# A change to a kernel

A Trainium2 kernel in Tile. Each change is traced through the code before it is run; then its result is given, and at the end why.

## The inputs

From the reference program:

~~~python
kernel_name = 'mk_gnn_preln_d1_gnn_r8_fca230'
_drawn_inputs = setup_inputs
def setup_inputs(seed: int=0):
    np.random.seed(seed)
    _w = jnp.asarray
    def _rec_inputs():
        import jax
        import jax.numpy as jnp
        _gk = jax.random.key(seed)
        x = -0.000202 + 1 * jax.random.normal(jax.random.fold_in(_gk, 1), (6250, 64), jnp.float32)
        _s = jax.random.randint(jax.random.fold_in(_gk, 2), (100000,), 0, 6250, jnp.int32)
        _d = jax.random.randint(jax.random.fold_in(_gk, 3), (100000,), 0, 6250, jnp.int32)
        _loop = jnp.arange(6250, dtype=jnp.int32)
        src = jnp.concatenate([_s, _d, _loop])
        dst = jnp.concatenate([_d, _s, _loop])
        _o = jnp.argsort(dst, stable=True)
        src = src[_o]
        dst = dst[_o]
        edge_attr_64 = -5.16925e-05 + 1.00005 * jax.random.normal(jax.random.fold_in(_gk, 11), (206250, 64), jnp.float32)
        return (x, src, dst, edge_attr_64)
    x, src, dst, edge_attr_64 = _rec_inputs()
    def _L0_gnn_setup():
        import jax, jax.numpy as jnp
        import numpy as np
        N_NODES = 12500
        N_EDGES = 200000
        D = 64
        key = jax.random.key(seed)
        ks = jax.random.split(key, 7)
        x = jax.random.normal(ks[0], (N_NODES, D), dtype=jnp.float32)
        edge_index = jax.random.randint(ks[1], (2, N_EDGES), 0, N_NODES, dtype=jnp.int64)
        edge_attr = jax.random.normal(ks[2], (N_EDGES, D), dtype=jnp.float32)
        s = 1.0 / np.sqrt(D)
        W1 = jax.random.normal(ks[3], (D, D), dtype=jnp.float32) * s
        b1 = jnp.zeros((D,), dtype=jnp.float32)
        W2 = jax.random.normal(ks[4], (D, D), dtype=jnp.float32) * s
        b2 = jnp.zeros((D,), dtype=jnp.float32)
        return {'x': x, 'edge_index': edge_index, 'edge_attr': edge_attr, 'W1': W1, 'b1': b1, 'W2': W2, 'b2': b2}
    _L0_gnn_all = _L0_gnn_setup()
    _L0_gnn_in = {k: v for k, v in _L0_gnn_all.items() if k in ('W1', 'b1', 'W2', 'b2')}
    del _L0_gnn_all
    return {'x': x, 'src': src, 'dst': dst, 'edge_attr_64': edge_attr_64, 'L0_gnn_W1': _L0_gnn_in['W1'], 'L0_gnn_b1': _L0_gnn_in['b1'], 'L0_gnn_W2': _L0_gnn_in['W2'], 'L0_gnn_b2': _L0_gnn_in['b2']}
def setup_inputs(seed=0):
    import zlib
    import numpy as np
    out = dict(_drawn_inputs(seed))
    spreads = {'L0_gnn_b1': (0.0, 0.8), 'L0_gnn_b2': (0.0, 0.8)}
    factors = {}
    for name, (base, spread) in spreads.items():
        noise = np.random.default_rng([zlib.crc32(name.encode()), seed]).standard_normal(out[name].shape)
        drawn = base * np.exp(spread * noise) if base else spread * noise
        out[name] = jnp.asarray(drawn.astype(out[name].dtype))
    for name, factor in factors.items():
        out[name] = (out[name] * factor).astype(out[name].dtype)
    return out
~~~

## The kernel

This version passes the check below.

~~~python
from contextlib import ExitStack
import concourse.bass as bass
import concourse.tile as tile
from concourse import mybir
from concourse.bass import ds
from concourse.masks import make_identity
from concourse._compat import with_exitstack
F32 = mybir.dt.float32
I32 = mybir.dt.int32
I16 = mybir.dt.int16
BF16 = mybir.dt.bfloat16
F16 = mybir.dt.float16
AF = mybir.ActivationFunctionType
ALU = mybir.AluOpType
AX = mybir.AxisListType
DVE = mybir.EngineType.DVE
N, E, D = 6250, 206250, 64
P = 128
G = 8
GE = P * G
NG = E // GE
TE = E - NG * GE
TP, TG = 71, 6
assert TP * TG == TE
TJ = 3
TD = TJ * P - (TE - P)
C = NG * G
CT = TJ + 1
W = 48
WB = 512
R = 4
NB = N // (P * R)
TN = N - NB * P * R
XC = 3
EPS = 1e-5
LOOK = 9
AHEAD = 6
LAG = 2
AB = 4
SB, BB, BN = 10, 5, 125
KB = SB * BB
PART = BB * BN
EVEN, ODD = 4, 2
T = EVEN + ODD
K0, K1 = 2, NG // 2
KS = K1 - K0
ROUND = 1.5 * 2 ** 23
BIAS = 4096
RV = 16
RAW = 4
READY = [min(NG, -(-E * P * R * (c + 1) // (N * GE)) + 1) for c in range(NB)]
@with_exitstack
def kernel_body(
    ctx: ExitStack,
    tc: tile.TileContext,
    x: bass.AP,
    src_main: bass.AP,
    src_tail: bass.AP,
    dst_main: bass.AP,
    dst_tail: bass.AP,
    edge_attr: bass.AP,
    w1: bass.AP,
    b1: bass.AP,
    w2: bass.AP,
    b2: bass.AP,
    out: bass.AP,
):
    nc = tc.nc
    ctx.enter_context(tc.manual_schedule())
    const = ctx.enter_context(tc.tile_pool(name="const", bufs=1))
    edge = ctx.enter_context(tc.tile_pool(name="edge", bufs=LOOK))
    work = ctx.enter_context(tc.tile_pool(name="work", bufs=2))
    dram = ctx.enter_context(tc.tile_pool(name="dram", bufs=1, space=bass.MemoryType.DRAM))
    psum = ctx.enter_context(tc.tile_pool(name="psum", bufs=2, space=bass.MemoryType.PSUM))
    src_sb = const.tile([P, C + CT], I32, name="src_sb")
    dst_sb = const.tile([P, C + CT], I32, name="dst_sb")
    nc.sync.dma_start(out=src_sb[:, :RAW * G], in_=src_main[:, :RAW * G])
    ln_stack = ExitStack()
    lnp = ln_stack.enter_context(tc.tile_pool(name="ln", bufs=2))
    x_sb = lnp.tile([P, NB + 1, R, D], F32, name="x_sb", bufs=1)
    for c in range(0, NB, XC):
        nc.sync.dma_start(
            out=x_sb[:, c:c + XC].rearrange("p b r d -> p b (r d)"),
            in_=x[c * P * R:(c + XC) * P * R, :].rearrange("(b p r) d -> p b (r d)", p=P, r=R),
        )
    nc.sync.dma_start(out=x_sb[:TN, NB, 0, :], in_=x[NB * P * R:, :])
    nc.scalar.dma_start(out=src_sb[:, RAW * G:C], in_=src_main[:, RAW * G:])
    nc.scalar.dma_start(out=dst_sb[:, :C], in_=dst_main)
    eps_sb = const.tile([P, 1], F32, name="eps_sb")
    nc.vector.memset(eps_sb, EPS)
    warm = const.tile([P, 1], F32, name="warm")
    nc.scalar.activation(warm, eps_sb, AF.Sqrt)
    for t_sb, tail in ((src_sb, src_tail), (dst_sb, dst_tail)):
        flat = tail.rearrange("p j -> (p j)")
        nc.scalar.dma_start(out=t_sb[:, C:C + TJ], in_=flat[:TJ * P].rearrange("(p j) -> p j", j=TJ))
        nc.scalar.dma_start(out=t_sb[:, C + TJ:], in_=flat[TE - P:].rearrange("(p j) -> p j", j=1))
    w1_sb = const.tile([D, D], F32, name="w1_sb")
    w2_sb = const.tile([D, D], F32, name="w2_sb")
    b1_sb = const.tile([D, 1], F32, name="b1_sb")
    b2_sb = const.tile([P, D], F32, name="b2_sb")
    nc.scalar.dma_start(out=w1_sb, in_=w1)
    nc.scalar.dma_start(out=w2_sb, in_=w2)
    nc.scalar.dma_start(out=b1_sb, in_=b1.rearrange("(d o) -> d o", o=1))
    nc.scalar.dma_start(out=b2_sb, in_=b2.rearrange("(o d) -> o d", o=1).to_broadcast([P, D]))
    ident = lnp.tile([P, P], F32, name="ident", bufs=1)
    make_identity(nc, ident)
    slots = const.tile([P, WB], F32, name="slots")
    nc.gpsimd.iota(slots, pattern=[[1, WB]], base=1, channel_multiplier=0,
                   allow_small_or_imprecise_dtypes=True)
    ones = const.tile([P, P], F32, name="ones")
    nc.vector.memset(ones, 1.0)
    wslots = psum.tile([P, P], F32, name="wslots", bufs=1)
    nc.vector.tensor_copy(wslots, slots[:, :P])
    ident_b = const.tile([P, P], BF16, name="ident_b")
    nc.vector.tensor_copy(ident_b, ident)
    ones_b = lnp.tile([P, P], BF16, name="ones_b", bufs=1)
    nc.vector.memset(ones_b, 1.0)
    upper = lnp.tile([P, P], BF16, name="upper", bufs=1)
    nc.gpsimd.affine_select(out=upper, in_=ones_b, compare_op=ALU.is_gt, fill=0.0, base=0,
                            pattern=[[1, P]], channel_multiplier=-1)
    ids = const.tile([P, SB], F32, name="ids")
    nc.gpsimd.iota(ids, pattern=[[P, SB]], base=BIAS, channel_multiplier=1,
                   allow_small_or_imprecise_dtypes=True)
    hp = const.tile([P, KB, 3, D], BF16, name="hp")
    nc.vector.memset(hp[:, KB - 1], 0.0)
    h_rows = dram.tile([N, D], F32, name="h_rows")
    z = const.tile([D, N + W], F32, name="z")
    nc.vector.memset(z[:, N:], 0.0)
    def attr_load(ea, g):
        if g < NG:
            nc.sync.dma_start(out=ea.rearrange("p j d -> p (j d)"),
                              in_=edge_attr[g * GE:(g + 1) * GE, :].rearrange("(p j) d -> p (j d)", j=G))
        else:
            nc.sync.dma_start(out=ea[:, :TJ].rearrange("p j d -> p (j d)"),
                              in_=edge_attr[C * P:(C + TJ) * P, :].rearrange("(p j) d -> p (j d)", j=TJ))
            nc.sync.dma_start(out=ea[:, TJ, :], in_=edge_attr[E - P:, :])
    def gather(xg, idx, n, rows):
        for j in range(n):
            nc.gpsimd.indirect_dma_start(
                out=xg[:, j, :], out_offset=None, in_=rows[:, :],
                in_offset=bass.IndirectOffsetOnAxis(ap=idx[:, j:j + 1], axis=0))
    def pool_cols(g):
        if g == NG:
            return CT
        return G - (ODD if g % 2 else EVEN) if K0 <= g // 2 < K1 else G
    def load(g):
        ea = edge.tile([P, G, D], F32, name="ea")
        attr_load(ea, g)
        xg = edge.tile([P, G, D], F32, name="xg")
        gather(xg, src_sb[:, cols_of(g)], pool_cols(g), x if g < RAW else h_rows)
        return ea, xg
    def cols_of(g):
        return slice(g * G, g * G + (G if g < NG else CT))
    loaded = [load(g) for g in range(RAW)]
    def ln_head(c):
        xv, p, n = ((x_sb[:, c:c + XC].rearrange("p b r d -> p (b r) d"), P, XC * R) if c < NB
                    else (x_sb[:TN, NB, 0:1, :], TN, 1))
        s = lnp.tile([P, XC * R], F32, name="ln_s")
        nc.vector.tensor_reduce(s[:p, :n], xv, AX.X, ALU.add)
        nc.vector.tensor_scalar_mul(s[:p, :n], s[:p, :n], 1.0 / D)
        xc = lnp.tile([P, XC * R, D], F32, name="ln_xc")
        nc.vector.tensor_tensor(xc[:p, :n], xv, s[:p, :n].unsqueeze(2).to_broadcast([p, n, D]), ALU.subtract)
        sq = lnp.tile([P, XC * R, D], F32, name="ln_sq")
        nc.scalar.activation(sq[:p, :n], xc[:p, :n], AF.Square)
        return c, xc, sq, p, n
    def ln_rows(c, xc, sq, p, n):
        v = lnp.tile([P, XC * R], F32, name="ln_v")
        nc.vector.tensor_reduce(v[:p, :n], sq[:p, :n], AX.X, ALU.add)
        nc.scalar.activation(v[:p, :n], v[:p, :n], AF.Sqrt, bias=eps_sb[:p], scale=1.0 / D)
        nc.vector.reciprocal(v[:p, :n], v[:p, :n])
        h = lnp.tile([P, XC * R, D], F32, name="ln_h", bufs=3)
        nc.vector.scalar_tensor_tensor(h[:p, :n], xc[:p, :n], 0.0,
                                       v[:p, :n].unsqueeze(2).to_broadcast([p, n, D]),
                                       op0=ALU.max, op1=ALU.mult)
        if c < NB:
            nc.sync.dma_start(
                out=h_rows[c * P * R:(c + XC) * P * R, :].rearrange("(b p r) d -> p b (r d)", p=P, r=R),
                in_=h.rearrange("p (b r) d -> p b (r d)", r=R),
            )
        else:
            nc.sync.dma_start(out=h_rows[NB * P * R:, :], in_=h[:TN, 0, :])
        return c, h
    def ln_turn(c, h):
        for b in range(XC if c < NB else 1):
            pt = psum.tile([D, R, P], F32, name="rows", bufs=2)
            n0 = (c + b) * P * R
            if c < NB:
                for r in range(R):
                    nc.tensor.transpose(pt[:, r, :], h[:, b * R + r, :], ident)
                nc.scalar.copy(z[:, n0:n0 + P * R].rearrange("d (p r) -> d r p", r=R), pt)
            else:
                nc.tensor.transpose(pt[:, 0, :TN], h[:TN, 0, :], ident[:TN, :TN])
                nc.scalar.copy(z[:, n0:N], pt[:, 0, :TN])
    part = const.tile([P, KS, T], BF16, name="part")
    node = const.tile([P, KS, T], F16, name="node")
    nodes_of = const.tile([P, BB], F32, name="nodes_of")
    nc.gpsimd.iota(nodes_of, pattern=[[P, BB]], base=1, channel_multiplier=1, allow_small_or_imprecise_dtypes=True)
    place = const.tile([P, KS, T], F32, name="place")
    spot_rows = dram.tile([KS * T, P], BF16, name="spot_rows")
    of_part = const.tile([P, SB], BF16, name="of_part")
    nc.gpsimd.iota(of_part, pattern=[[1, SB]], base=0, channel_multiplier=0, allow_small_or_imprecise_dtypes=True)
    fits = const.tile([P, KS, T], F32, name="fits")
    def of_sets(t_sb, even):
        v = t_sb[:, K0 * 2 * G:K1 * 2 * G].rearrange("p (k j) -> p k j", j=2 * G)
        return v[:, :, G - EVEN:G] if even else v[:, :, 2 * G - ODD:]
    def whole(out, a, by):
        nc.vector.tensor_scalar(out, a, 1.0 / by, 0.5 / by - 0.5, op0=ALU.mult, op1=ALU.add)
        nc.vector.tensor_scalar(out, out, ROUND, ROUND, op0=ALU.add, op1=ALU.subtract)
    def ranks(pool):
        src_f = pool.tile([P, KS, T], F32, name="src_f")
        nc.vector.tensor_copy(src_f[:, :, :EVEN], of_sets(src_sb, True))
        nc.vector.tensor_copy(src_f[:, :, EVEN:], of_sets(src_sb, False))
        pt = pool.tile([P, KS, T], F32, name="pt")
        whole(pt, src_f, PART)
        nc.vector.scalar_tensor_tensor(src_f, pt, float(-PART), src_f, op0=ALU.mult, op1=ALU.add)
        yield
        mine = pool.tile([P, SB, KS, T], BF16, name="mine")
        for m in range(SB):
            nc.vector.tensor_scalar(mine[:, m], pt, float(m), None, op0=ALU.is_equal)
        yield
        block = pool.tile([P, KS, T], F32, name="block")
        whole(block, src_f, BN)
        nc.vector.scalar_tensor_tensor(src_f, block, float(P - BN), src_f, op0=ALU.mult, op1=ALU.add)
        nc.vector.tensor_scalar(node, src_f, 1.0, None, op0=ALU.add)
        nc.vector.tensor_copy(part, pt)
        yield
        where = pool.tile([P, KS, T], F32, name="where")
        for m in range(SB):
            for k in (0, KS // 2):
                ks = slice(k, k + KS // 2)
                before = psum.tile([P, KS // 2, T], F32, name="pick", bufs=2)
                nc.tensor.matmul(before, upper, mine[:, m, ks], start=True, stop=False)
                for d in range(1, T):
                    nc.tensor.matmul(before[:, :, d:], ones_b, mine[:, m, ks, :T - d], start=False, stop=(d == T - 1))
                if m == 0:
                    nc.vector.tensor_tensor(where[:, ks], before, mine[:, m, ks], ALU.mult)
                else:
                    here = pool.tile([P, KS // 2, T], F32, name="here", bufs=2)
                    nc.vector.scalar_tensor_tensor(here, before, float(m * P), mine[:, m, ks], op0=ALU.add, op1=ALU.mult)
                    nc.vector.tensor_tensor(where[:, ks], where[:, ks], here, ALU.add)
            if m >= 2:
                yield
        nc.vector.scalar_tensor_tensor(place, pt, float(-P), where, op0=ALU.mult, op1=ALU.add)
        nc.vector.tensor_scalar(fits, place, float(P), None, op0=ALU.is_lt)
        nc.vector.scalar_tensor_tensor(place, place, 1.0, fits, op0=ALU.add, op1=ALU.mult)
    def combine(xg, ea, n):
        nc.vector.tensor_tensor(xg[:, :n], xg[:, :n], ea[:, :n], ALU.add)
        msg = work.tile([P, G, D], F32, name="msg", bufs=3)
        nc.scalar.activation(msg[:, :n], xg[:, :n], AF.Relu)
        return msg
    left = const.tile([P, C + CT], I16, name="left")
    flag = const.tile([1, 1], I32, name="flag")
    def find_left():
        nc.vector.tensor_scalar(left, slot, 1.0, None, op0=ALU.is_lt)
        nc.vector.scalar_tensor_tensor(left, slot, float(W), left, op0=ALU.is_gt, op1=ALU.add)
        nc.vector.scalar_tensor_tensor(left, dst_sb, 1.0, left, op0=ALU.add, op1=ALU.mult)
        nc.vector.memset(left[:TD, C + TJ:], 0.0)
        most = const.tile([P, 1], F32, name="most")
        nc.vector.tensor_reduce(most, left, AX.X, ALU.max)
        pf = psum.tile([P, R * D], F32, name="rows", bufs=2)
        nc.tensor.matmul(pf[0:1, 0:1], most, ones[:, 0:1], start=True, stop=True)
        done = const.tile([1, NG + 1], F32, name="done")
        for c in range(-1, NB):
            to = READY[c + 1] + 1 if c + 1 < NB else NG + 1
            fr = READY[c] + 1 if c >= 0 else 0
            if fr < to:
                nc.vector.memset(done[:, fr:to], float(P * R * (c + 1)))
        nc.vector.tensor_tensor(done, base, done, ALU.is_lt)
        late = const.tile([1, 1], F32, name="late")
        nc.vector.tensor_reduce(late, done, AX.X, ALU.max)
        nc.vector.tensor_tensor(flag, late, pf[0:1, 0:1], ALU.add)
    starts = {}
    def window_start(g):
        if g % RV == 0:
            n = min(RV, NG + 1 - g)
            _, vals = nc.values_load_multi_w_load_instructions(
                dst_sb[0:1, g * G:(g + n - 1) * G + 1:G], engines=(DVE,), min_val=0, max_val=N - 1,
                skip_runtime_bounds_check_because="dst holds numbers of nodes")
            for k, v in enumerate(vals):
                starts[g + k] = v
        return starts.pop(g)
    holds, masks, backs, sources, spots, found, picked, halves = {}, {}, {}, {}, {}, {}, {}, {}
    def hold(k):
        oh = hot.tile([P, T, P], F16, name="holds")
        nc.vector.tensor_tensor(oh, place[:, k - K0].unsqueeze(2).to_broadcast([P, T, P]),
                                wslots.unsqueeze(1).to_broadcast([P, T, P]), ALU.is_equal)
        holds[k] = oh
    def mask(k):
        at = hot.tile([P, T, SB], F16, name="at", bufs=1)
        nc.vector.tensor_tensor(at, part[:, k - K0].unsqueeze(2).to_broadcast([P, T, SB]),
                                of_part.unsqueeze(1).to_broadcast([P, T, SB]), ALU.is_equal)
        mk = hot.tile([P, T, SB], F16, name="mask")
        nc.vector.tensor_tensor(mk, at, node[:, k - K0].unsqueeze(2).to_broadcast([P, T, SB]), ALU.mult)
        masks[k] = mk
    def source(k):
        oh, mk = holds.pop(k), masks.pop(k)
        ps = psum.tile([SB, P], F32, name="rows", bufs=2)
        for t in range(T):
            nc.tensor.matmul(ps, mk[:, t, :], oh[:, t, :], start=(t == 0), stop=(t == T - 1))
        col = hot.tile([SB, P], I16, name="source")
        nc.scalar.copy(col, ps)
        line = dram.tile([SB, P], I16, name="source_row", bufs=3)
        nc.sync.dma_start(out=line, in_=col)
        sources[k] = hot.tile([P, SB * P], I16, name="sources")
        nc.sync.dma_start(out=sources[k], in_=line.rearrange("(o m) s -> o (m s)", o=1).to_broadcast([P, SB * P]))
    def spot(k):
        spots[k] = hot.tile([P, T * P], BF16, name="spots")
        nc.sync.dma_start(out=spots[k], in_=spot_rows[(k - K0) * T:(k - K0 + 1) * T, :]
                          .rearrange("(o t) s -> o (t s)", o=1).to_broadcast([P, T * P]))
    def find(k):
        row = sources.pop(k)
        found[k] = hot.tile([P, BB, SB, P], BF16, name="found")
        for b in range(BB):
            nc.vector.tensor_scalar(found[k][:BN, b].rearrange("p m s -> p (m s)"), row[:BN], nodes_of[:BN, b:b + 1], None,
                                    op0=ALU.is_equal)
    def back(k):
        row = spots.pop(k).bitcast(I16)
        backs[k] = hot.tile([P, SB, T, P], BF16, name="backs")
        for m in range(SB):
            nc.vector.tensor_scalar(backs[k][:, m].rearrange("p t s -> p (t s)"), row, ids[:, m:m + 1], None,
                                    op0=ALU.is_equal)
    def slots_of(k, m, n):
        ps = psum.tile([P, 2, 3 * D], F32, name="rows", bufs=2)
        for i in range(n):
            for b in range(BB):
                nc.tensor.matmul(ps[:, i], found[k][:BN, b, m + i, :],
                                 hp[:BN, (m + i) * BB + b].rearrange("p t d -> p (t d)"),
                                 start=(b == 0), stop=(b == BB - 1))
        if m == 0:
            picked[k] = hot.tile([P, SB, 3 * D], BF16, name="picked")
        halves[k, m] = ps[:, :n]
    def slots_out(k, m, n):
        nc.scalar.copy(picked[k][:, m:m + n], halves.pop((k, m)))
    def room(g):
        m = pool_cols(g) if g < NG else G
        _, _, ea, pks = taken[g]
        for i in range(0, G - m, 2):
            n = min(2, G - m - i)
            pk = psum.tile([P, 2, 4, D], F32, name="pick", bufs=2)
            nc.scalar.copy(pk[:, :n, 3], ea[:, m + i:m + i + n])
            pks.append((pk, i, n))
    def pick(g):
        k, t0 = g // 2, EVEN if g % 2 else 0
        for pk, i, n in taken[g][3]:
            for u in range(n):
                for m in range(SB):
                    nc.tensor.matmul(pk[:, u, :3].rearrange("p t d -> p (t d)"), backs[k][:, m, t0 + i + u, :],
                                     picked[k][:, m], start=(m == 0), stop=(m == SB - 1))
    def norm_edges(xg):
        s = work.tile([P, G], F32, name="raw_s")
        nc.vector.tensor_reduce(s, xg, AX.X, ALU.add)
        nc.vector.tensor_scalar_mul(s, s, 1.0 / D)
        nc.vector.tensor_tensor(xg, xg, s.unsqueeze(2).to_broadcast([P, G, D]), ALU.subtract)
        sq = work.tile([P, G, D], F32, name="msg", bufs=3)
        nc.scalar.activation(sq, xg, AF.Square)
        next(steps, None)
        v = work.tile([P, G], F32, name="raw_v")
        nc.vector.tensor_reduce(v, sq, AX.X, ALU.add)
        nc.scalar.activation(v, v, AF.Sqrt, bias=eps_sb, scale=1.0 / D)
        next(steps, None)
        nc.vector.reciprocal(v, v)
        nc.vector.scalar_tensor_tensor(xg, xg, 0.0, v.unsqueeze(2).to_broadcast([P, G, D]),
                                       op0=ALU.max, op1=ALU.mult)
    aggs, hots, taken, msgs, banks = {}, {}, {}, {}, []
    def sum_into_z(g):
        at = window_start(g)
        nc.vector.tensor_tensor(z[:, ds(at, W)], z[:, ds(at, W)], aggs.pop(g), ALU.add)
    def one_hot(g):
        n = G if g < NG else CT
        oh = work.tile([P, G, W], F32, name="oh")
        nc.vector.tensor_tensor(
            oh[:, :n], slot[:, cols_of(g)].unsqueeze(2).to_broadcast([P, n, W]),
            wslots[:, :W].unsqueeze(1).to_broadcast([P, n, W]), ALU.is_equal)
        hots[g] = oh
    def enter(g):
        if g <= NG and g not in taken:
            ea, xg = loaded[g] if g < RAW else load(g)
            taken[g] = [None, xg, ea, []]
    def take(g):
        if g <= NG:
            enter(g)
            n = pool_cols(g)
            full = psum.tile([P, G, D], F32, name="full", bufs=2)
            nc.scalar.copy(full[:, :n], taken[g][2][:, :n])
            taken[g][0] = full
    def messages(g):
        n, m = (G, pool_cols(g)) if g < NG else (CT, CT)
        full, xg, _, pks = taken.pop(g)
        if g < RAW:
            norm_edges(xg)
        nc.vector.tensor_tensor(full[:, :m], full[:, :m], xg[:, :m], ALU.add)
        for pk, i, c in pks:
            nc.vector.tensor_reduce(full[:, m + i:m + i + c], pk[:, :c].rearrange("p j t d -> p j d t"),
                                    AX.X, ALU.add)
        msg = work.tile([P, G, D], F32, name="msg", bufs=3)
        nc.scalar.activation(msg[:, :n], full[:, :n], AF.Relu)
        msgs[g] = msg
    def window_sum(g):
        n, oh, msg = G if g < NG else CT, hots.pop(g), msgs.pop(g)
        if g % AB == 0:
            banks.append(psum.tile([D, AB, W], F32, name="agg", bufs=1))
        pa = banks[-1][:, g % AB]
        for j in range(n):
            nc.tensor.matmul(pa, msg[:, j, :], oh[:, j, :], start=(j == 0), stop=(j == n - 1))
        aggs[g] = pa
    def hidden(c):
        n0 = c * P * R
        p, r = (P, R) if c < NB else (TN, 1)
        p1 = psum.tile([D, P * R], F32, name="rows", bufs=2)
        nc.tensor.matmul(p1[:, :p * r], w1_sb, z[:, n0:n0 + p * r], start=True, stop=True)
        xb = work.tile([P, R, D], F32, name="xb")
        nc.sync.dma_start(out=xb[:p, :r].rearrange("p r d -> p (r d)"),
                          in_=x[n0:n0 + p * r, :].rearrange("(p r) d -> p (r d)", r=r))
        h1 = work.tile([D, R, P], F32, name="h1")
        nc.scalar.activation(h1[:, :r, :p], p1[:, :p * r].rearrange("d (p r) -> d r p", r=r), AF.Relu, bias=b1_sb)
        return h1, xb
    def result(c, h1, xb):
        n0 = c * P * R
        p, r = (P, R) if c < NB else (TN, 1)
        p2 = psum.tile([P, R * D], F32, name="rows", bufs=2)
        for k in range(r):
            nc.tensor.matmul(p2[:p, k * D:(k + 1) * D], h1[:, k, :p], w2_sb, start=True, stop=True)
        o = work.tile([P, R, D], F32, name="o")
        nc.scalar.copy(o[:p, :r].rearrange("p r d -> p (r d)"), p2[:p, :r * D])
        return o, xb
    def store(c, o, xb):
        n0 = c * P * R
        p, r = (P, R) if c < NB else (TN, 1)
        nc.vector.tensor_tensor(xb[:p, :r], xb[:p, :r], b2_sb[:p].unsqueeze(1).to_broadcast([p, r, D]), ALU.add)
        nc.vector.tensor_tensor(o[:p, :r], o[:p, :r], xb[:p, :r], ALU.add)
        nc.sync.dma_start(out=out[n0:n0 + p * r, :].rearrange("(p r) d -> p (r d)", r=r),
                          in_=o[:p, :r].rearrange("p r d -> p (r d)"))
    hid, res = {}, {}
    def blocks_behind(g):
        for c in sorted(res):
            store(c, *res.pop(c))
        for c in sorted(hid):
            res[c] = result(c, *hid.pop(c))
        for c in range(NB):
            if READY[c] == g:
                hid[c] = hidden(c)
    def is_set(k):
        return K0 <= k < K1
    def half(g, groups=True, sets=True):
        k, even = g // 2, g % 2 == 0
        now = sets and is_set(k + 1)
        first = (((0, 2),) if even else ((4, 2), (6, 2))) if now else ()
        if groups:
            enter(g + AHEAD)
        for c in first:
            slots_of(k + 1, *c)
        if even and sets:
            if is_set(k + 2):
                source(k + 2)
            if is_set(k + 3):
                spot(k + 3)
        for c in first:
            slots_out(k + 1, *c)
        if groups:
            if g >= LAG:
                sum_into_z(g - LAG)
                blocks_behind(g - LAG)
            messages(g)
        if now and not even:
            slots_of(k + 1, 8, 2)
        if groups:
            take(g + 1)
        if now and not even:
            slots_out(k + 1, 8, 2)
        ahead = sets and g < NG and is_set((g + 1) // 2)
        if ahead:
            room(g + 1)
        if groups and g >= 1:
            window_sum(g - 1)
        if now and even:
            slots_of(k + 1, 2, 2)
            slots_out(k + 1, 2, 2)
        if ahead:
            pick(g + 1)
        if even:
            if now:
                back(k + 1)
            if sets and is_set(k + 3):
                mask(k + 3)
        elif sets:
            if is_set(k + 2):
                find(k + 2)
            if is_set(k + 3):
                hold(k + 3)
        if groups:
            one_hot(g)
        if g == 8:
            find_left()
    heads, rows = [], []
    with tc.tile_pool(name="rank", bufs=1) as rank:
        steps = ranks(rank)
        for c in range(0, NB + 1, XC):
            heads.append(ln_head(c))
            if len(heads) > 1:
                rows.append(ln_rows(*heads[-2]))
                next(steps)
            if len(rows) > 1:
                ln_turn(*rows[-2])
        rows.append(ln_rows(*heads[-1]))
        ln_turn(*rows[-2])
        ln_turn(*rows[-1])
        base = const.tile([1, NG + 1], F32, name="base")
        nc.vector.tensor_copy(base, dst_sb[0:1, 0:C + 1:G])
        pb = psum.tile([P, R * D], F32, name="rows", bufs=2)
        nc.tensor.matmul(pb[:, :NG + 1], ones[0:1, :], base, start=True, stop=True)
        slot = const.tile([P, C + CT], I16, name="slot")
        nc.vector.scalar_tensor_tensor(
            slot[:, :C].rearrange("p (g j) -> p g j", j=G),
            dst_sb[:, :C].rearrange("p (g j) -> p g j", j=G), 1.0,
            pb[:, :NG].unsqueeze(2).to_broadcast([P, NG, G]), op0=ALU.add, op1=ALU.subtract)
        nc.vector.scalar_tensor_tensor(
            slot[:, C:], dst_sb[:, C:], 1.0,
            pb[:, NG:NG + 1].to_broadcast([P, CT]), op0=ALU.add, op1=ALU.subtract)
        nc.vector.memset(slot[:TD, C + TJ:], 0.0)
        for g in range(AHEAD):
            enter(g)
        take(0)
        for g in range(2 * K0):
            half(g, sets=False)
        for _ in steps:
            pass
    ln_stack.close()
    nc.vector.tensor_tensor(of_sets(slot, True), of_sets(slot, True), fits[:, :, :EVEN], ALU.mult)
    nc.vector.tensor_tensor(of_sets(slot, False), of_sets(slot, False), fits[:, :, EVEN:], ALU.mult)
    with tc.tile_pool(name="nodes", bufs=2) as nodes:
        for k, n in ((0, KB // 2), (KB // 2, KB - 1 - KB // 2), (KB - 1, 1)):
            p = min(BN, N - k * BN)
            h = nodes.tile([P, KB // 2, D], F32, name="h_nodes")
            if p == BN:
                nc.sync.dma_start(out=h[:BN, :n], in_=h_rows[k * BN:(k + n) * BN, :].rearrange("(k p) d -> p k d", p=BN))
            else:
                nc.sync.dma_start(out=h[:p, 0, :], in_=h_rows[k * BN:, :])
            nc.scalar.copy(hp[:p, k:k + n, 0, :], h[:p, :n])
            nc.vector.tensor_tensor(h[:p, :n], h[:p, :n], hp[:p, k:k + n, 0, :], ALU.subtract)
            nc.scalar.copy(hp[:p, k:k + n, 1, :], h[:p, :n])
            nc.vector.tensor_tensor(hp[:p, k:k + n, 2, :], h[:p, :n], hp[:p, k:k + n, 1, :], ALU.subtract)
        spot_f = nodes.tile([P, KS, T], F32, name="spot_f", bufs=1)
        nc.vector.scalar_tensor_tensor(spot_f, part, float(P), place, op0=ALU.mult, op1=ALU.add)
        spot_i = nodes.tile([P, KS * T], I16, name="spot_i", bufs=1)
        nc.vector.scalar_tensor_tensor(spot_i, spot_f.rearrange("p k t -> p (k t)"), float(BIAS - 1),
                                       fits.rearrange("p k t -> p (k t)"), op0=ALU.add, op1=ALU.mult)
        for c in range(0, KS * T, P):
            n = min(P, KS * T - c)
            turned = psum.tile([P, P], BF16, name="rows", bufs=2)
            nc.tensor.transpose(turned[:n], spot_i[:, c:c + n].bitcast(BF16), ident_b)
            sp = nodes.tile([P, P], BF16, name="sp")
            nc.scalar.copy(sp[:n], turned[:n])
            nc.sync.dma_start(out=spot_rows[c:c + n, :], in_=sp[:n])
    hot = ctx.enter_context(tc.tile_pool(name="hot", bufs=2))
    spot(K0)
    hold(K0)
    mask(K0)
    for g in range(2 * K0):
        half(g, groups=False)
    for g in range(2 * K0, NG + 1):
        half(g)
    window_sum(NG)
    for g in range(NG + 1 - LAG, NG + 1):
        sum_into_z(g)
        blocks_behind(g)
    blocks_behind(NG + 1)
    blocks_behind(NG + 2)
    store(NB, *result(NB, *hidden(NB)))
    def all_windows(msg, lf, n):
        for w in range(0, N, WB):
            wn = min(WB, N - w)
            lw = work.tile([P, G], F32, name="lw")
            nc.vector.tensor_scalar(lw[:, :n], lf, float(w), None, op0=ALU.subtract)
            pw = psum.tile([D, WB], F32, name="rows", bufs=2)
            for j in range(n):
                ow = work.tile([P, WB], F32, name="ow")
                nc.vector.tensor_scalar(ow[:, :wn], slots[:, :wn], lw[:, j:j + 1], None, op0=ALU.is_equal)
                nc.tensor.matmul(pw[:, :wn], msg[:, j, :], ow[:, :wn], start=(j == 0), stop=(j == n - 1))
            nc.vector.tensor_tensor(z[:, w:w + wn], z[:, w:w + wn], pw[:, :wn], ALU.add)
    any_left = nc.values_load(flag[0:1, 0:1], min_val=0, max_val=P * N)
    with tc.If(any_left > 0):
        with tc.For_i(0, NG, 1) as i:
            idx = work.tile([P, G], I32, name="idx")
            lf = work.tile([P, G], F32, name="lf")
            nc.vector.tensor_copy(idx, src_sb[:, ds(i * G, G)])
            nc.vector.tensor_copy(lf, left[:, ds(i * G, G)])
            ea = edge.tile([P, G, D], F32, name="ea")
            nc.sync.dma_start(out=ea.rearrange("p j d -> p (j d)"),
                              in_=edge_attr[ds(i * GE, GE), :].rearrange("(p j) d -> p (j d)", j=G))
            xg = edge.tile([P, G, D], F32, name="xg")
            gather(xg, idx, G, h_rows)
            all_windows(combine(xg, ea, G), lf, G)
        ea = edge.tile([P, G, D], F32, name="ea")
        attr_load(ea, NG)
        xg = edge.tile([P, G, D], F32, name="xg")
        gather(xg, src_sb[:, C:], CT, h_rows)
        all_windows(combine(xg, ea, CT), left[:, C:], CT)
        for c in range(NB + 1):
            store(c, *result(c, *hidden(c)))
_OUTS = [((N, D), 'float32')]
def kernel(x, src, dst, edge_attr_64, L0_gnn_W1, L0_gnn_b1, L0_gnn_W2, L0_gnn_b2):
    import numpy as _np
    import concourse.bacc as _bacc
    import concourse.tile as _tile
    from concourse import mybir as _mybir
    from concourse.bass_utils import run_bass_kernel_spmd as _run
    def groups(a):
        a = _np.asarray(a)
        main = a[:NG * GE].reshape(NG, P, G).transpose(1, 0, 2).reshape(P, NG * G)
        return main, a[NG * GE:].reshape(TP, TG)
    src_main, src_tail = groups(src)
    dst_main, dst_tail = groups(dst)
    ins = {
        "x": x, "src_main": src_main, "src_tail": src_tail, "dst_main": dst_main, "dst_tail": dst_tail,
        "edge_attr": edge_attr_64, "w1": L0_gnn_W1, "b1": L0_gnn_b1, "w2": L0_gnn_W2, "b2": L0_gnn_b2,
    }
    nc = _bacc.Bacc("TRN2", target_bir_lowering=False, num_devices=1)
    arrays, args = {}, []
    for name, a in ins.items():
        a = _np.ascontiguousarray(a)
        arrays[f"in_{name}_dram"] = a
        args.append(nc.dram_tensor(f"in_{name}_dram", a.shape, _mybir.dt.from_np(a.dtype), kind="ExternalInput").ap())
    for i, (shape, dtype) in enumerate(_OUTS):
        dt = _mybir.dt.from_np(_np.dtype(dtype))
        args.append(nc.dram_tensor(f"out_{i}_dram", shape, dt, kind="ExternalOutput").ap())
    with _tile.TileContext(nc) as tc:
        kernel_body(tc, *args)
    r = _run(nc, [arrays], core_ids=[0])
    got = tuple(r.results[0][f"out_{i}_dram"] for i in range(len(_OUTS)))
    return got[0]
~~~

## The check

Each version is built for the chip and then run in the instruction-level simulator with its race detector on. The run must end, and the outputs must be finite and agree with the reference within bounds. A version can fail by a data race, a semaphore race, a deadlock, NaN or inf, wrong values, a read of memory that it has not written, or a refusal by the build. The simulator fills memory that was never written with NaN and refuses most reads of bytes that still belong to an earlier tile. Tile gives a tile its slot at its first write; tiles of one tag take their slots in the order in which the code first writes them, while other ready work may be reordered; a deadlock over slots is found when the kernel is built.

## Change 1, to the kernel above

~~~diff
--- before.py
+++ after.py
@@ -31,7 +31,7 @@
 R = 4
 NB = N // (P * R)
 TN = N - NB * P * R
-XC = 3
+XC = 2
 EPS = 1e-5
 LOOK = 9
 AHEAD = 6
@@ -77,13 +77,12 @@
     nc.sync.dma_start(out=src_sb[:, :RAW * G], in_=src_main[:, :RAW * G])
     ln_stack = ExitStack()
     lnp = ln_stack.enter_context(tc.tile_pool(name="ln", bufs=2))
-    x_sb = lnp.tile([P, NB + 1, R, D], F32, name="x_sb", bufs=1)
-    for c in range(0, NB, XC):
+    x_sb = lnp.tile([BN, SB, BB, D], F32, name="x_sb", bufs=1)
+    for m in range(0, SB, XC):
         nc.sync.dma_start(
-            out=x_sb[:, c:c + XC].rearrange("p b r d -> p b (r d)"),
-            in_=x[c * P * R:(c + XC) * P * R, :].rearrange("(b p r) d -> p b (r d)", p=P, r=R),
+            out=x_sb[:, m:m + XC].rearrange("p m b d -> p m (b d)"),
+            in_=x[m * PART:(m + XC) * PART, :].rearrange("(m p b) d -> p m (b d)", p=BN, b=BB),
         )
-    nc.sync.dma_start(out=x_sb[:TN, NB, 0, :], in_=x[NB * P * R:, :])
     nc.scalar.dma_start(out=src_sb[:, RAW * G:C], in_=src_main[:, RAW * G:])
     nc.scalar.dma_start(out=dst_sb[:, :C], in_=dst_main)
     eps_sb = const.tile([P, 1], F32, name="eps_sb")
@@ -121,8 +120,7 @@
     ids = const.tile([P, SB], F32, name="ids")
     nc.gpsimd.iota(ids, pattern=[[P, SB]], base=BIAS, channel_multiplier=1,
                    allow_small_or_imprecise_dtypes=True)
-    hp = const.tile([P, KB, 3, D], BF16, name="hp")
-    nc.vector.memset(hp[:, KB - 1], 0.0)
+    hp = const.tile([BN, KB, 3, D], BF16, name="hp")
     h_rows = dram.tile([N, D], F32, name="h_rows")
     z = const.tile([D, N + W], F32, name="z")
     nc.vector.memset(z[:, N:], 0.0)
@@ -152,54 +150,56 @@
     def cols_of(g):
         return slice(g * G, g * G + (G if g < NG else CT))
     loaded = [load(g) for g in range(RAW)]
-    def ln_head(c):
-        xv, p, n = ((x_sb[:, c:c + XC].rearrange("p b r d -> p (b r) d"), P, XC * R) if c < NB
-                    else (x_sb[:TN, NB, 0:1, :], TN, 1))
-        s = lnp.tile([P, XC * R], F32, name="ln_s")
-        nc.vector.tensor_reduce(s[:p, :n], xv, AX.X, ALU.add)
-        nc.vector.tensor_scalar_mul(s[:p, :n], s[:p, :n], 1.0 / D)
-        xc = lnp.tile([P, XC * R, D], F32, name="ln_xc")
-        nc.vector.tensor_tensor(xc[:p, :n], xv, s[:p, :n].unsqueeze(2).to_broadcast([p, n, D]), ALU.subtract)
-        sq = lnp.tile([P, XC * R, D], F32, name="ln_sq")
-        nc.scalar.activation(sq[:p, :n], xc[:p, :n], AF.Square)
-        return c, xc, sq, p, n
-    def ln_rows(c, xc, sq, p, n):
-        v = lnp.tile([P, XC * R], F32, name="ln_v")
-        nc.vector.tensor_reduce(v[:p, :n], sq[:p, :n], AX.X, ALU.add)
-        nc.scalar.activation(v[:p, :n], v[:p, :n], AF.Sqrt, bias=eps_sb[:p], scale=1.0 / D)
-        nc.vector.reciprocal(v[:p, :n], v[:p, :n])
-        h = lnp.tile([P, XC * R, D], F32, name="ln_h", bufs=3)
-        nc.vector.scalar_tensor_tensor(h[:p, :n], xc[:p, :n], 0.0,
-                                       v[:p, :n].unsqueeze(2).to_broadcast([p, n, D]),
+    def ln_head(m):
+        n = XC * BB
+        xv = x_sb[:, m:m + XC].rearrange("p m b d -> p (m b) d")
+        s = lnp.tile([BN, n], F32, name="ln_s")
+        nc.vector.tensor_reduce(s, xv, AX.X, ALU.add)
+        nc.vector.tensor_scalar_mul(s, s, 1.0 / D)
+        xc = lnp.tile([BN, n, D], F32, name="ln_xc", bufs=3)
+        nc.vector.tensor_tensor(xc, xv, s.unsqueeze(2).to_broadcast([BN, n, D]), ALU.subtract)
+        sq = lnp.tile([BN, n, D], F32, name="ln_sq")
+        nc.scalar.activation(sq, xc, AF.Square)
+        return m, xc, sq
+    def ln_rows(m, xc, sq):
+        n = XC * BB
+        v = lnp.tile([BN, n], F32, name="ln_v")
+        nc.vector.tensor_reduce(v, sq, AX.X, ALU.add)
+        nc.scalar.activation(v, v, AF.Sqrt, bias=eps_sb[:BN], scale=1.0 / D)
+        nc.vector.reciprocal(v, v)
+        h = lnp.tile([BN, n, D], F32, name="ln_h", bufs=SB // XC)
+        nc.vector.scalar_tensor_tensor(h, xc, 0.0, v.unsqueeze(2).to_broadcast([BN, n, D]),
                                        op0=ALU.max, op1=ALU.mult)
-        if c < NB:
-            nc.sync.dma_start(
-                out=h_rows[c * P * R:(c + XC) * P * R, :].rearrange("(b p r) d -> p b (r d)", p=P, r=R),
-                in_=h.rearrange("p (b r) d -> p b (r d)", r=R),
-            )
-        else:
-            nc.sync.dma_start(out=h_rows[NB * P * R:, :], in_=h[:TN, 0, :])
-        return c, h
-    def ln_turn(c, h):
-        for b in range(XC if c < NB else 1):
-            pt = psum.tile([D, R, P], F32, name="rows", bufs=2)
-            n0 = (c + b) * P * R
-            if c < NB:
-                for r in range(R):
-                    nc.tensor.transpose(pt[:, r, :], h[:, b * R + r, :], ident)
-                nc.scalar.copy(z[:, n0:n0 + P * R].rearrange("d (p r) -> d r p", r=R), pt)
-            else:
-                nc.tensor.transpose(pt[:, 0, :TN], h[:TN, 0, :], ident[:TN, :TN])
-                nc.scalar.copy(z[:, n0:N], pt[:, 0, :TN])
+        nc.sync.dma_start(
+            out=h_rows[m * PART:(m + XC) * PART, :].rearrange("(m p b) d -> p m (b d)", p=BN, b=BB),
+            in_=h.rearrange("p (m b) d -> p m (b d)", b=BB),
+        )
+        return m, h
+    def ln_turn(m, h):
+        for i in range(XC):
+            zv = z[:, (m + i) * PART:(m + i + 1) * PART].rearrange("d (p b) -> d b p", b=BB)
+            for b, n in ((0, 3), (3, 2)):
+                pt = psum.tile([D, 3, BN], F32, name="rows", bufs=2)
+                for r in range(n):
+                    nc.tensor.transpose(pt[:, r, :], h[:, i * BB + b + r, :], ident[:BN, :BN])
+                nc.scalar.copy(zv[:, b:b + n], pt[:, :n])
+    def ln_parts(m, h):
+        hv = hp[:, m * BB:(m + XC) * BB]
+        rest = lnp.tile([BN, XC * BB, D], F32, name="ln_xc", bufs=3)
+        nc.scalar.copy(hv[:, :, 0], h)
+        yield
+        nc.vector.tensor_tensor(rest, h, hv[:, :, 0], ALU.subtract)
+        nc.scalar.copy(hv[:, :, 1], rest)
+        yield
+        nc.vector.tensor_tensor(hv[:, :, 2], rest, hv[:, :, 1], ALU.subtract)
     part = const.tile([P, KS, T], BF16, name="part")
     node = const.tile([P, KS, T], F16, name="node")
     nodes_of = const.tile([P, BB], F32, name="nodes_of")
-    nc.gpsimd.iota(nodes_of, pattern=[[P, BB]], base=1, channel_multiplier=1, allow_small_or_imprecise_dtypes=True)
+    nc.gpsimd.iota(nodes_of, pattern=[[1, BB]], base=1, channel_multiplier=BB, allow_small_or_imprecise_dtypes=True)
     place = const.tile([P, KS, T], F32, name="place")
     spot_rows = dram.tile([KS * T, P], BF16, name="spot_rows")
     of_part = const.tile([P, SB], BF16, name="of_part")
     nc.gpsimd.iota(of_part, pattern=[[1, SB]], base=0, channel_multiplier=0, allow_small_or_imprecise_dtypes=True)
-    fits = const.tile([P, KS, T], F32, name="fits")
     def of_sets(t_sb, even):
         v = t_sb[:, K0 * 2 * G:K1 * 2 * G].rearrange("p (k j) -> p k j", j=2 * G)
         return v[:, :, G - EVEN:G] if even else v[:, :, 2 * G - ODD:]
@@ -218,9 +218,6 @@
         for m in range(SB):
             nc.vector.tensor_scalar(mine[:, m], pt, float(m), None, op0=ALU.is_equal)
         yield
-        block = pool.tile([P, KS, T], F32, name="block")
-        whole(block, src_f, BN)
-        nc.vector.scalar_tensor_tensor(src_f, block, float(P - BN), src_f, op0=ALU.mult, op1=ALU.add)
         nc.vector.tensor_scalar(node, src_f, 1.0, None, op0=ALU.add)
         nc.vector.tensor_copy(part, pt)
         yield
@@ -241,8 +238,23 @@
             if m >= 2:
                 yield
         nc.vector.scalar_tensor_tensor(place, pt, float(-P), where, op0=ALU.mult, op1=ALU.add)
+        fits = pool.tile([P, KS, T], F32, name="fits")
         nc.vector.tensor_scalar(fits, place, float(P), None, op0=ALU.is_lt)
         nc.vector.scalar_tensor_tensor(place, place, 1.0, fits, op0=ALU.add, op1=ALU.mult)
+        spot_f = pool.tile([P, KS, T], F32, name="src_f")
+        nc.vector.scalar_tensor_tensor(spot_f, pt, float(P), place, op0=ALU.mult, op1=ALU.add)
+        spot_i = pool.tile([P, KS * T], I16, name="spot_i")
+        nc.vector.scalar_tensor_tensor(spot_i, spot_f.rearrange("p k t -> p (k t)"), float(BIAS - 1),
+                                       fits.rearrange("p k t -> p (k t)"), op0=ALU.add, op1=ALU.mult)
+        for c in range(0, KS * T, P):
+            n = min(P, KS * T - c)
+            turned = psum.tile([P, P], BF16, name="rows", bufs=2)
+            nc.tensor.transpose(turned[:n], spot_i[:, c:c + n].bitcast(BF16), ident_b)
+            sp = work.tile([P, P], BF16, name="sp")
+            nc.scalar.copy(sp[:n], turned[:n])
+            nc.sync.dma_start(out=spot_rows[c:c + n, :], in_=sp[:n])
+        nc.vector.tensor_tensor(of_sets(slot, True), of_sets(slot, True), fits[:, :, :EVEN], ALU.mult)
+        nc.vector.tensor_tensor(of_sets(slot, False), of_sets(slot, False), fits[:, :, EVEN:], ALU.mult)
     def combine(xg, ea, n):
         nc.vector.tensor_tensor(xg[:, :n], xg[:, :n], ea[:, :n], ALU.add)
         msg = work.tile([P, G, D], F32, name="msg", bufs=3)
@@ -324,7 +336,7 @@
         for i in range(n):
             for b in range(BB):
                 nc.tensor.matmul(ps[:, i], found[k][:BN, b, m + i, :],
-                                 hp[:BN, (m + i) * BB + b].rearrange("p t d -> p (t d)"),
+                                 hp[:, (m + i) * BB + b].rearrange("p t d -> p (t d)"),
                                  start=(b == 0), stop=(b == BB - 1))
         if m == 0:
             picked[k] = hot.tile([P, SB, 3 * D], BF16, name="picked")
@@ -346,6 +358,15 @@
                 for m in range(SB):
                     nc.tensor.matmul(pk[:, u, :3].rearrange("p t d -> p (t d)"), backs[k][:, m, t0 + i + u, :],
                                      picked[k][:, m], start=(m == 0), stop=(m == SB - 1))
+    def fill():
+        split_step()
+        next(steps, None)
+        split_step()
+    def split_step():
+        while split:
+            if next(split[0], True) is None:
+                break
+            split.pop(0)
     def norm_edges(xg):
         s = work.tile([P, G], F32, name="raw_s")
         nc.vector.tensor_reduce(s, xg, AX.X, ALU.add)
@@ -353,11 +374,11 @@
         nc.vector.tensor_tensor(xg, xg, s.unsqueeze(2).to_broadcast([P, G, D]), ALU.subtract)
         sq = work.tile([P, G, D], F32, name="msg", bufs=3)
         nc.scalar.activation(sq, xg, AF.Square)
-        next(steps, None)
+        fill()
         v = work.tile([P, G], F32, name="raw_v")
         nc.vector.tensor_reduce(v, sq, AX.X, ALU.add)
         nc.scalar.activation(v, v, AF.Sqrt, bias=eps_sb, scale=1.0 / D)
-        next(steps, None)
+        fill()
         nc.vector.reciprocal(v, v)
         nc.vector.scalar_tensor_tensor(xg, xg, 0.0, v.unsqueeze(2).to_broadcast([P, G, D]),
                                        op0=ALU.max, op1=ALU.mult)
@@ -403,14 +424,20 @@
         for j in range(n):
             nc.tensor.matmul(pa, msg[:, j, :], oh[:, j, :], start=(j == 0), stop=(j == n - 1))
         aggs[g] = pa
+    xbs = {}
+    def old_rows(c):
+        n0 = c * P * R
+        p, r = (P, R) if c < NB else (TN, 1)
+        xb = work.tile([P, R, D], F32, name="xb")
+        nc.sync.dma_start(out=xb[:p, :r].rearrange("p r d -> p (r d)"),
+                          in_=x[n0:n0 + p * r, :].rearrange("(p r) d -> p (r d)", r=r))
+        return xb
     def hidden(c):
         n0 = c * P * R
         p, r = (P, R) if c < NB else (TN, 1)
         p1 = psum.tile([D, P * R], F32, name="rows", bufs=2)
         nc.tensor.matmul(p1[:, :p * r], w1_sb, z[:, n0:n0 + p * r], start=True, stop=True)
-        xb = work.tile([P, R, D], F32, name="xb")
-        nc.sync.dma_start(out=xb[:p, :r].rearrange("p r d -> p (r d)"),
-                          in_=x[n0:n0 + p * r, :].rearrange("(p r) d -> p (r d)", r=r))
+        xb = xbs.pop(c) if c in xbs else old_rows(c)
         h1 = work.tile([D, R, P], F32, name="h1")
         nc.scalar.activation(h1[:, :r, :p], p1[:, :p * r].rearrange("d (p r) -> d r p", r=r), AF.Relu, bias=b1_sb)
         return h1, xb
@@ -441,12 +468,11 @@
                 hid[c] = hidden(c)
     def is_set(k):
         return K0 <= k < K1
-    def half(g, groups=True, sets=True):
+    def half(g, sets=True):
         k, even = g // 2, g % 2 == 0
         now = sets and is_set(k + 1)
         first = (((0, 2),) if even else ((4, 2), (6, 2))) if now else ()
-        if groups:
-            enter(g + AHEAD)
+        enter(g + AHEAD)
         for c in first:
             slots_of(k + 1, *c)
         if even and sets:
@@ -456,21 +482,19 @@
                 spot(k + 3)
         for c in first:
             slots_out(k + 1, *c)
-        if groups:
-            if g >= LAG:
-                sum_into_z(g - LAG)
-                blocks_behind(g - LAG)
-            messages(g)
+        if g >= LAG:
+            sum_into_z(g - LAG)
+            blocks_behind(g - LAG)
+        messages(g)
         if now and not even:
             slots_of(k + 1, 8, 2)
-        if groups:
-            take(g + 1)
+        take(g + 1)
         if now and not even:
             slots_out(k + 1, 8, 2)
         ahead = sets and g < NG and is_set((g + 1) // 2)
         if ahead:
             room(g + 1)
-        if groups and g >= 1:
+        if g >= 1:
             window_sum(g - 1)
         if now and even:
             slots_of(k + 1, 2, 2)
@@ -487,15 +511,14 @@
                 find(k + 2)
             if is_set(k + 3):
                 hold(k + 3)
-        if groups:
-            one_hot(g)
+        one_hot(g)
         if g == 8:
             find_left()
     heads, rows = [], []
     with tc.tile_pool(name="rank", bufs=1) as rank:
         steps = ranks(rank)
-        for c in range(0, NB + 1, XC):
-            heads.append(ln_head(c))
+        for m in range(0, SB, XC):
+            heads.append(ln_head(m))
             if len(heads) > 1:
                 rows.append(ln_rows(*heads[-2]))
                 next(steps)
@@ -504,6 +527,7 @@
         rows.append(ln_rows(*heads[-1]))
         ln_turn(*rows[-2])
         ln_turn(*rows[-1])
+        split = [ln_parts(*r) for r in rows]
         base = const.tile([1, NG + 1], F32, name="base")
         nc.vector.tensor_copy(base, dst_sb[0:1, 0:C + 1:G])
         pb = psum.tile([P, R * D], F32, name="rows", bufs=2)
@@ -522,49 +546,38 @@
         take(0)
         for g in range(2 * K0):
             half(g, sets=False)
+        while split:
+            split_step()
         for _ in steps:
             pass
     ln_stack.close()
-    nc.vector.tensor_tensor(of_sets(slot, True), of_sets(slot, True), fits[:, :, :EVEN], ALU.mult)
-    nc.vector.tensor_tensor(of_sets(slot, False), of_sets(slot, False), fits[:, :, EVEN:], ALU.mult)
-    with tc.tile_pool(name="nodes", bufs=2) as nodes:
-        for k, n in ((0, KB // 2), (KB // 2, KB - 1 - KB // 2), (KB - 1, 1)):
-            p = min(BN, N - k * BN)
-            h = nodes.tile([P, KB // 2, D], F32, name="h_nodes")
-            if p == BN:
-                nc.sync.dma_start(out=h[:BN, :n], in_=h_rows[k * BN:(k + n) * BN, :].rearrange("(k p) d -> p k d", p=BN))
-            else:
-                nc.sync.dma_start(out=h[:p, 0, :], in_=h_rows[k * BN:, :])
-            nc.scalar.copy(hp[:p, k:k + n, 0, :], h[:p, :n])
-            nc.vector.tensor_tensor(h[:p, :n], h[:p, :n], hp[:p, k:k + n, 0, :], ALU.subtract)
-            nc.scalar.copy(hp[:p, k:k + n, 1, :], h[:p, :n])
-            nc.vector.tensor_tensor(hp[:p, k:k + n, 2, :], h[:p, :n], hp[:p, k:k + n, 1, :], ALU.subtract)
-        spot_f = nodes.tile([P, KS, T], F32, name="spot_f", bufs=1)
-        nc.vector.scalar_tensor_tensor(spot_f, part, float(P), place, op0=ALU.mult, op1=ALU.add)
-        spot_i = nodes.tile([P, KS * T], I16, name="spot_i", bufs=1)
-        nc.vector.scalar_tensor_tensor(spot_i, spot_f.rearrange("p k t -> p (k t)"), float(BIAS - 1),
-                                       fits.rearrange("p k t -> p (k t)"), op0=ALU.add, op1=ALU.mult)
-        for c in range(0, KS * T, P):
-            n = min(P, KS * T - c)
-            turned = psum.tile([P, P], BF16, name="rows", bufs=2)
-            nc.tensor.transpose(turned[:n], spot_i[:, c:c + n].bitcast(BF16), ident_b)
-            sp = nodes.tile([P, P], BF16, name="sp")
-            nc.scalar.copy(sp[:n], turned[:n])
-            nc.sync.dma_start(out=spot_rows[c:c + n, :], in_=sp[:n])
     hot = ctx.enter_context(tc.tile_pool(name="hot", bufs=2))
-    spot(K0)
-    hold(K0)
-    mask(K0)
-    for g in range(2 * K0):
-        half(g, groups=False)
+    for k in (K0, K0 + 1):
+        hold(k)
+        mask(k)
+        source(k)
+        spot(k)
+    back(K0)
+    find(K0)
+    for m in range(0, SB, 2):
+        slots_of(K0, m, 2)
+        slots_out(K0, m, 2)
+    room(2 * K0)
+    pick(2 * K0)
+    spot(K0 + 2)
+    hold(K0 + 2)
+    mask(K0 + 2)
+    find(K0 + 1)
     for g in range(2 * K0, NG + 1):
         half(g)
+    xbs[NB] = old_rows(NB)
+    for c in sorted(hid):
+        res[c] = result(c, *hid.pop(c))
     window_sum(NG)
+    for c in sorted(res):
+        store(c, *res.pop(c))
     for g in range(NG + 1 - LAG, NG + 1):
         sum_into_z(g)
-        blocks_behind(g)
-    blocks_behind(NG + 1)
-    blocks_behind(NG + 2)
     store(NB, *result(NB, *hidden(NB)))
     def all_windows(msg, lf, n):
         for w in range(0, N, WB):
~~~

### Trace

1. Hunks, in order.
- `XC` goes 3 → 2. `x_sb` becomes `[BN, SB, BB, D]`, filled by five DMAs; the tail load goes.
- `hp` has 125 partitions; its memset goes.
- `ln_head`/`ln_rows`/`ln_turn` work on parts of 625 nodes. Tag `ln_xc` gets 3 bufs and `ln_h` 5. New generator `ln_parts` fills `hp`.
- `nodes_of` is now `1 + 5p + b`. `block` goes, and `fits` moves from `const` to `rank`.
- The end of `ranks` gains `spot_f` (tag `src_f`), `spot_i`, the transposes (`rows`), `sp` (in `work`), the `spot_rows` stores and the two `slot` multiplies.
- New `fill`, `split_step`, `old_rows`, `xbs`. `half` loses `groups`.
- Pool `nodes` goes. The set prologue and the tail are rewritten.

2. Node numbering. SB·PART = 10·625 = 6250 = N, so no tail remains. `"(m p b) d -> p m (b d)"` puts node 625m + 5p + b at `x_sb[p, m, b]`. First trip m=0 covers rows 0..1249, third 2500..3749, last m=8 covers 5000..6249. The `h_rows` store uses the same pattern, so DRAM rows stay in natural order and the gathers by `src` remain right.

3. `ln_turn`: `zv` is `"d (p b) -> d b p"` over columns 625(m+i) onward. `pt[:, r, :]` is the transpose of `h[:, i*BB + b + r, :]`, [125,64] → [64,125], with `ident[:BN, :BN]`. The copy puts partition p at column 625(m+i) + 5p + b + r. The pairs (0,3) and (3,2) cover b = 0..4. A `pt` row is 3·125·4 = 1500 bytes, inside one 2 KiB bank, at offsets 0, 500, 1000, all 4-byte aligned. All ten parts write `z[:, :6250]`; columns from N on keep their memset.

4. Does the loop turn every part? m = 0,2,4,6,8 gives five heads. `ln_turn` gets row 0 on trip 2, row 1 on trip 3, row 2 on trip 4; after the loop rows 3 and 4. `next(steps)` runs four times, as before (the old range(0,13,3) also had five trips).

5. Selection of nodes. `src_f` after `pt` is src − 625·part, so `node` is 1..625, exact in F16. `source` sums at most one node per place, and `find` compares with `nodes_of[p,b] = 1+5p+b`. `slots_of` pairs `found[k][:BN, b, m+i, :]` with `hp[:, (m+i)*BB + b]`. `ln_parts` writes `h[:, i*BB+b]` at `hp[:, (m+i)*BB+b]`, which is node 625(m+i)+5p+b. The numbering agrees. The dropped `block` step had served the old 128-stride numbering only.

6. Is every byte of `hp` written before the first read? Each `ln_parts` writes planes 0, 1, 2 of ten columns, and five generators cover 50 = KB on all 125 partitions. `next(split[0], True) is None` breaks on a yield; an exhausted generator returns True, is popped, and the next one starts. `fill` calls `split_step` twice, eight fills give 16 calls, and 10 yields plus the last finish need 11. `while split` backs it up before `ln_stack.close()`. The memset is not missed. Arithmetic is unchanged: bf16 of h, bf16 of the remainder, bf16 of what is left.

7. Slots in `ln`. Could `rest`, sharing `ln_xc`, lock up? `xc` of part 4 is last read in `ln_rows` before any `rest` is written. Rests come one after another, each finished within its generator before the next is first written. `ln_h` has five slots for five tiles, so `h` survives until `ln_parts`. No slot wait points to later code.

8. When does the end of `ranks` run? Yields: 3, then m = 2..9 gives 8, so 11. Four calls occur in the LN loop and eight in `norm_edges` for g = 0..3. The twelfth, second fill of g = 3, runs the end. `slot` is assigned before the first `half`, so the closure cell is full and its bytes written. The multiplies change columns from group 4 on; `one_hot(4)` and `find_left` (g=8) come later.

9. New code in that end. `spot_f` with tag `src_f`, bufs 1: the old tile's last read is the `node` write, earlier, so the slot is free. `pt` in place of `part` holds the same integers 0..9. `turned` uses `rows`: pending users there? `pb` was last read when building `slot`, no `halves` are open with sets off, and `hidden(0)` waits for READY[0] = 17+1 = 18. Hence both slots turn over: five trips, n = 128 four times then 76 (KS·T = 588). `sp` is written over [:n] only and stored over [:n] only. The 1176-byte `spot_i` is I16, bitcast to BF16 for the same kind of transpose into a BF16 tile: aligned pairs at unit step, which the Trainium skill's PSUM page says land in place.

10. Space. `const` is near 74,000 B without `fits`, `edge` 36,864, `work` near 22,300 with `sp`. With `ln` (12,800+7,680+5,120+12,800+about 1,300 = 39,700) and `rank` (2,352·6+11,760-byte `mine`+1,176 with `here` counted = near 27,000 at most), the total is near 200,000 of about 212,800 B. Later `hot` is about 76,100, total near 209,300, which is within 5 KiB of the limit. Against the version that passed, this phase loses `fits` (2,352) and gains `sp` (2·256 = 512): 1,840 bytes less, with `hot` unchanged. Space closes by that difference. PSUM tags stay at 1+2+2+2+1 = 8 banks.

11. Prologue. For k = 2, 3: `hold`, `mask`, `source`, `spot`, each two-buffered and consumed. `back(2)` pops spots[2]; `find(2)` pops sources[2]. `slots_of` for m = 0,2,4,6,8 each followed by its copy, so `rows` turns over. `room(4)` needs `taken[4]`: `enter` reached 9 in the first four halves. It takes two `pick` slots (i = 0, 2), and `pick(4)` follows. `spot(4)` takes the slot of spots 2, already read by `back(2)`; `hold(4)`, `mask(4)` take slots read by `source(2)`; `find(3)` uses the second `found` slot.

12. State on entering `half(4)`: found[3], holds/masks[4], spots[3] and [4] are needed. `slots_of(3,0,2)`, `source(4)`, then `spot(5)`: its slot is that of spots 3, whose reader `back(3)` is later in the same half. Is that a cycle? In the old prologue `half(2)` likewise issued `spot(4)` before `back(2)` with spots 2 and 3 live. In detail, `spot(5)` waits on the sync queue for `back(3)`. `back(3)` is a DVE read of spots 3, already loaded. Between them on DVE stand `sum_into_z(2)`, `messages(4)` and the like, fed by tiles whose loads were issued up to AHEAD = 6 groups before; `source(4)`'s DMAs precede `spot(5)`. The first DMA queued behind it, `ea` of group 11, is not needed by `half(4)`. So `back(3)` is reached and the wait ends.

13. Tail. READY[11] = 198+1 = 199, so `hidden(11)` runs in `half(201)`; READY[10] = 183 is long stored. `hid` = {11}, `res` empty. `old_rows(12)` takes the other `xb` slot, free since block 10's store. `result(11)`, `window_sum(201)`, `store(11)`, sums 200 and 201, then `hidden(12)` pops `xbs`. No READY exceeds 199, so dropping `blocks_behind(200..203)` loses nothing, and `done` still flags late windows. In the `If`, `xbs` is empty and `old_rows` reloads.

14. Weighing. The riskiest access is the read of `hp` under the new order 5p+b; `channel_multiplier=BB` in `nodes_of` closes it. The next is the spot wait, closed in step 12. No fault is found, so the forecast is a pass, the remaining doubt lying in slot ordering.

Verdict before the run: it passes the check (chance of passing: 87 in 100).

### Result

The version passed the check. It also gave the right result on a Trainium2 chip.

## Why change 1 passed

A near version read memory that it had not written, or went out of bounds:

~~~text
RuntimeError: Attempt to read data for sbuf tensor hp_120 (id: 22) accessed memory that's partially uninitialized
~~~

From that version to this one:

~~~diff
--- before.py
+++ after.py
@@ -360,5 +360,8 @@
                                      picked[k][:, m], start=(m == 0), stop=(m == SB - 1))
     def fill():
+        split_step()
         next(steps, None)
+        split_step()
+    def split_step():
         while split:
             if next(split[0], True) is None:
@@ -466,10 +469,9 @@
     def is_set(k):
         return K0 <= k < K1
-    def half(g, groups=True, sets=True):
+    def half(g, sets=True):
         k, even = g // 2, g % 2 == 0
         now = sets and is_set(k + 1)
         first = (((0, 2),) if even else ((4, 2), (6, 2))) if now else ()
-        if groups:
-            enter(g + AHEAD)
+        enter(g + AHEAD)
         for c in first:
             slots_of(k + 1, *c)
@@ -481,13 +483,11 @@
         for c in first:
             slots_out(k + 1, *c)
-        if groups:
-            if g >= LAG:
-                sum_into_z(g - LAG)
-                blocks_behind(g - LAG)
-            messages(g)
+        if g >= LAG:
+            sum_into_z(g - LAG)
+            blocks_behind(g - LAG)
+        messages(g)
         if now and not even:
             slots_of(k + 1, 8, 2)
-        if groups:
-            take(g + 1)
+        take(g + 1)
         if now and not even:
             slots_out(k + 1, 8, 2)
@@ -495,5 +495,5 @@
         if ahead:
             room(g + 1)
-        if groups and g >= 1:
+        if g >= 1:
             window_sum(g - 1)
         if now and even:
@@ -512,6 +512,5 @@
             if is_set(k + 3):
                 hold(k + 3)
-        if groups:
-            one_hot(g)
+        one_hot(g)
         if g == 8:
             find_left()
@@ -548,13 +547,26 @@
         for g in range(2 * K0):
             half(g, sets=False)
+        while split:
+            split_step()
         for _ in steps:
             pass
     ln_stack.close()
     hot = ctx.enter_context(tc.tile_pool(name="hot", bufs=2))
-    spot(K0)
-    hold(K0)
-    mask(K0)
-    for g in range(2 * K0):
-        half(g, groups=False)
+    for k in (K0, K0 + 1):
+        hold(k)
+        mask(k)
+        source(k)
+        spot(k)
+    back(K0)
+    find(K0)
+    for m in range(0, SB, 2):
+        slots_of(K0, m, 2)
+        slots_out(K0, m, 2)
+    room(2 * K0)
+    pick(2 * K0)
+    spot(K0 + 2)
+    hold(K0 + 2)
+    mask(K0 + 2)
+    find(K0 + 1)
     for g in range(2 * K0, NG + 1):
         half(g)
~~~

The place most easily broken is the filling of `hp`, which now has no `nodes` pool and no memset behind it. Its only writers are the five `ln_parts` generators, advanced from `norm_edges` through `fill()`. Each has two yields, so ten yielding calls and one finishing call are needed: 11 in all.

`norm_edges` runs for groups 0 to 3 and calls `fill()` twice, so there are 8 fills. In the near version a fill advanced `split` once and nothing drained it afterwards. Eight advances stop at the second yield of the fourth generator. Plane 2 of columns 30 to 39 and every plane of columns 40 to 49 then stay unwritten. The message names `hp_120` as "partially uninitialized". In code order the first bad read is likely `slots_of` for m = 6, whose columns start at 30.

Here `split_step()` stands on both sides of `next(steps, None)`, giving 16 calls, so the eleventh finishes the last generator. `while split: split_step()` before `ln_stack.close()` guarantees completion whatever the count. The rule is the check's own: memory must be written before it is read. The order inside `hp` also holds: 5p + b in the loads, in `nodes_of` with `channel_multiplier=BB`, and in `zv`.

The trace in hindsight. The forecast was right. Step 6 decided it: "eight fills give 16 calls, and 10 yields plus the last finish need 11" recounts correctly, and it is the count that the near version lacks. Step 14 ranked the node order as the riskiest read; the near run shows the completeness of `hp`, closed in step 6, to be the tested risk.

One count in step 10 is off: "2,352·6". The `rank` pool holds `src_f`, `pt`, `where` and `fits` plus two halves of `here`, which is 2,352·5; with `mine` and `spot_i` that makes 24,696 bytes, still below the bound given.

The build and run settle the space total and the wait of `spot(5)` on `back(3)`, for this program.

To carry over. When a buffer's writers become generators advanced from other code, count the advances against the yields plus the final finish, and look for a drain before the first read and before the source pool closes.
